# A change to a kernel

A Trainium2 kernel in raw Bass. Each change is traced through the code before it is run; then its result is given, and at the end why.

## The inputs

From the reference program:

~~~python
kernel_name = 'mk_conv_attn_hybrid_d2_conv_nchw512_r4_4c7895'
~~~

The reference program's inputs, by name, type and shape:

~~~text
x: float32 [4, 128, 16, 16]
L0_conv_wq: float32 [16, 128]
L0_conv_bq: float32 [16]
L0_conv_wk: float32 [16, 128]
L0_conv_bk: float32 [16]
L0_conv_wv: float32 [128, 128]
L0_conv_bv: float32 [128]
L0_conv_gamma: float32 [1]
L1_attn_Wk: float32 [128, 128]
L1_attn_Wq: float32 [128, 128]
L1_attn_Wv: float32 [128, 128]
L1_ffn_gate_w: float32 [8, 128]
L1_ffn_w1: float32 [8, 512, 128]
L1_ffn_b1: float32 [8, 512]
L1_ffn_w2: float32 [8, 128, 512]
L1_ffn_b2: float32 [8, 128]
~~~

## The kernel

This version passes the check below.

~~~python
import numpy as np
import concourse.bass as bass
from concourse import mybir
from concourse.alu_op_type import AluOpType as ALU
from contextlib import ExitStack
B, C, H, W = 4, 128, 16, 16
TOK = H * W
T = B * TOK
HALF = T // 2
NHALF = T // HALF
C8 = C // 8
QK = 32 + C8
HEADS, DK = 8, 16
E, HID = 8, 512
MT = HID // 128
W2N = 2
J = W // W2N
KQ, K4 = 4, 4
TILES = HALF // 128
EPS = 1e-5
GR, HR = 4, 4
BIG = 1e38
RSQRT_MAGIC = float(0x5F3759DF - (1 << 22))
ID0, AVG0, ONE0, MASK0, INDEX0, CONSTS = 0, 128, 256, 320, 323, 331
def hybrid_program(nc, x_in, x_kh_in_dram, convw, convb, bv, gamma, attw, gate, w12, b1, b2, consts, out):
    f32, f32r, i32 = mybir.dt.float32, mybir.dt.float32r, mybir.dt.int32
    ACT = mybir.ActivationFunctionType
    AX = mybir.AxisListType
    scratch = nc.dram_tensor("attn_scratch", (KQ, 128, K4 * J * W), f32, kind="Internal").ap()
    with ExitStack() as ctx:
        def sb(name, shape, dt=f32):
            return ctx.enter_context(nc.sbuf_tensor(name, shape, dt))
        def sem(name):
            return ctx.enter_context(nc.semaphore(name))
        cst = sb("cst", [128, CONSTS])
        ident, avg = cst[:, ID0:ID0 + 128], cst[:, AVG0:AVG0 + 128]
        ones_par = cst[:, ONE0:ONE0 + 64].rearrange("p (g c) -> p g c", g=2)
        lo_mask, hi_mask, row16 = (cst[:, c:c + 1] for c in (MASK0, MASK0 + 1, MASK0 + 2))
        index = cst[:, INDEX0:INDEX0 + E]
        convw_sb = sb("convw_sb", [128, QK + C])
        convb_sb = sb("convb_sb", [QK, 2])
        bv_sb = sb("bv_sb", [128, C])
        gamma_sb = sb("gamma_sb", [128, 1])
        attw_sb = sb("attw_sb", [128, 5 * 128])
        gate_sb = sb("gate_sb", [128, E])
        b2_sb = sb("b2_sb", [E, 128])
        raw = [sb(f"raw{s}", [128, 2 * HID]) for s in range(2)]
        b1c = [sb(f"b1c{s}", [128, MT]) for s in range(2)]
        wst = [[sb(f"wst{s}_{n}", [128, HID], f32r) for n in ("w1h", "w1l", "w2h", "w2l")] for s in range(2)]
        x_sb = sb("x_sb", [128, T])
        t1 = sb("t1", [128, T])
        t2 = sb("t2", [128, T])
        xn = sb("xn", [128, T])
        dev = sb("dev", [128, T])
        sq = sb("sq", [128, T])
        table = sb("table", [1, 2])
        combB = sb("combB", [128, NHALF, E, HALF])
        room = combB[:, :, :, :].rearrange("p a e t -> p (a e t)")
        A = room[:, 0:2048].rearrange("p (k j v) -> p k j v", k=W, j=J)
        S = room[:, 2048:4096].rearrange("p (q j k v) -> p q j k v", q=KQ, j=J, k=K4)
        AT = room[:, 4096:6144].rearrange("p (t n) -> p t n", t=2)
        vT = room[:, 6144:7168].rearrange("p (i c) -> p i c", c=C)
        x_kh = room[:, 7168:8192]
        cq = xn[0:C8, :]
        ck = dev[0:C8, :]
        nv, ny, na = (sb(n, [128, TILES]) for n in ("nv", "ny", "na"))
        cmax = sb("cmax", [128, KQ, J, K4])
        csum = sb("csum", [128, KQ, K4 * J])
        crcp = sb("crcp", [128, KQ, K4 * J])
        kh = [sb(f"kh{g}", [128, T], f32r) for g in range(2)]
        kl = [sb(f"kl{g}", [128, T], f32r) for g in range(2)]
        qh = [sb(f"qh{g}", [128, HALF], f32r) for g in range(2)]
        qs = [sb(f"qs{g}", [128, T], f32r) for g in range(2)]
        q1 = [sb(f"q1{g}", [128, T], f32r) for g in range(2)]
        vpad = sb("vpad", [128, T // 128, HEADS, 32])
        nmx = sb("nmx", [128, 2, T // 128, 128])
        probs = sb("probs", [128, 2, 4, 2, TOK])
        att = sb("att", [128, 2, TOK])
        g_top = sb("g_top", [128, TILES, 8])
        g_at = sb("g_at", [128, TILES, 8], mybir.dt.uint32)
        g_oh1 = sb("g_oh1", [128, TILES, E])
        g_oh2 = sb("g_oh2", [128, TILES, E])
        g_gap, g_exp, g_sum, g_rcp = (sb(n, [128, TILES]) for n in ("g_gap", "g_exp", "g_sum", "g_rcp"))
        comb = sb("comb", [128, NHALF, TILES, E])
        combT = sb("combT", [E, T])
        x2h = sb("x2h", [128, T], f32r)
        x2l = sb("x2l", [128, T], f32r)
        G = sb("G", [128, GR, HALF])
        hh = [sb(f"hh{i}", [128, HALF], f32r) for i in range(HR)]
        hl = [sb(f"hl{i}", [128, HALF], f32r) for i in range(HR)]
        part = sb("part", [128, 2, HALF])
        PS = ctx.enter_context(nc.psum_tensor("PS", [128, 8, 512], f32))
        x_in_s = [sem(f"x_in{p}") for p in range(NHALF)]
        x_kh_in, bv_in = sem("x_kh_in"), sem("bv_in")
        convw_in, attw_in, cst_in, w_in = sem("convw_in"), sem("attw_in"), sem("cst_in"), [sem(f"w_in{s}") for s in range(2)]
        whi1_ready, whi2_ready = sem("whi1_ready"), sem("whi2_ready")
        b1_in = [sem(f"b1_in{s}") for s in range(2)]
        proj_done, cq_ready, ck_ready = sem("proj_done"), sem("cq_ready"), sem("ck_ready")
        vT_done, vT_ready, energy_done = sem("vT_done"), sem("vT_ready"), sem("energy_done")
        cmax_ready, shifted, exp_ready = sem("cmax_ready"), sem("shifted"), sem("exp_ready")
        csum_ready, crcp_ready, A_ready = sem("csum_ready"), sem("crcp_ready"), sem("A_ready")
        A_out = [sem(f"A_out{i}") for i in range(KQ)]
        AT_in = [sem(f"AT_in{i}") for i in range(KQ)]
        conv_done, t1_ready = sem("conv_done"), sem("t1_ready")
        table_loaded = sem("table_loaded")
        mean_done, dev_ready, sq_ready = sem("mean_done"), sem("dev_ready"), sem("sq_ready")
        var_done, spread_done, rstd_ready, xn_ready = sem("var_done"), sem("spread_done"), sem("rstd_ready"), sem("xn_ready")
        qkv_done, hi_ready, lo_ready = sem("qkv_done"), sem("hi_ready"), sem("lo_ready")
        v_done, v_ready, vzero = sem("v_done"), sem("v_ready"), sem("vzero")
        raw_done, max_ready, q1_ready = sem("raw_done"), sem("max_ready"), sem("q1_ready")
        nmT_done, nmT_ready = sem("nmT_done"), sem("nmT_ready")
        score_done, prob_ready, pv_done = sem("score_done"), sem("prob_ready"), sem("pv_done")
        rcp_ready, att_ready, t2_ready = sem("rcp_ready"), sem("att_ready"), sem("t2_ready")
        logits_done, x2h_ready, x2l_ready = sem("logits_done"), sem("x2h_ready"), sem("x2l_ready")
        gstep, gap_ready, gexp_ready, comb_ready = sem("gstep"), sem("gap_ready"), sem("gexp_ready"), sem("comb_ready")
        onehot_ready, gsum_ready, grcp_ready = sem("onehot_ready"), sem("gsum_ready"), sem("grcp_ready")
        combT_done, combT_ready, bias_done, acc_ready = sem("combT_done"), sem("combT_ready"), sem("bias_done"), sem("acc_ready")
        combB_done, combB_ready = sem("combB_done"), sem("combB_ready")
        wlo1_ready, wlo2_ready, up_done, gelu_done = sem("wlo1_ready"), sem("wlo2_ready"), sem("up_done"), sem("gelu_done")
        hh_ready, hl_ready, down_done = sem("hh_ready"), sem("hl_ready"), sem("down_done")
        part_ready, acc_done, out_sent = sem("part_ready"), sem("acc_done"), sem("out_sent")
        block = ctx.enter_context(nc.Block())
        def cols(p):
            return slice(p * HALF, (p + 1) * HALF)
        RAW_SLOTS = [[(4, 5), (6, 7)], [(5,), (6,), (7,)]]
        SCORE_SLOTS = [[(0, 1), (2, 3)], [(4,), (5,), (6,)]]
        PV_BANK = [6, 7, 7, 7]
        SLOTS = [4 // len(RAW_SLOTS[p][0]) for p in range(NHALF)]
        def slots_before(p, n):
            return 4 * sum(SLOTS[:p]) + n * SLOTS[p]
        VISITS = NHALF * E
        LAG = 3
        FREE = 12
        WEIGH_LAG = 8
        MEAN_BANK = [0, 4, 4, 4]
        VAR_BANK = [1, 5, 5, 5]
        QK_BANK = [0, 1, 2, 3]
        V_BANK = [4, 6]
        U_BANK, Y_BANK, GATE_BANK = (0, 1), (2, 3), 4
        GATING = [0, 31]
        RAW0, RAW_STEPS, SCORES, UNIT_STEPS, ATTEND_LAST, NORM = 1, 12, 14, 3, 24, 28
        G_LOGITS, G_ORDER, G_EXP, G_WEIGHTS, G_ROWS, G_BIAS, G_SPREAD = 0, 1, 3, 3, 5, 6, 7
        LAST_UNIT = 7
        def raw_slots(n):
            n -= RAW0
            if n < 0 or n >= RAW_STEPS:
                return []
            slots = TILES * SLOTS[1]
            return [(TILES + r // SLOTS[1], r % SLOTS[1])
                    for r in range(n * slots // RAW_STEPS, (n + 1) * slots // RAW_STEPS)]
        def scores_unit(n):
            u, rest = divmod(n - SCORES, UNIT_STEPS)
            return 4 + u if rest == 0 and 0 <= u < 4 else None
        def attend_unit(n):
            return LAST_UNIT if n == ATTEND_LAST else scores_unit(n - UNIT_STEPS) if n < ATTEND_LAST else None
        def spread_experts(g):
            return range(E)[2 * (g - G_SPREAD):2 * (g - G_SPREAD + 1)] if g >= G_SPREAD else []
        @block.sync
        def _(sp):
            for p in range(NHALF):
                sp.dma_start(x_sb[:, cols(p)], x_in[:, cols(p)]).then_inc(x_in_s[p], 16)
            sp.dma_start(x_kh[:, :], x_kh_in_dram).then_inc(x_kh_in, 16)
            sp.dma_start(attw_sb[:, :], attw).then_inc(attw_in, 16)
            def visit_weights(k, s):
                e = k % E if isinstance(k, int) else k - E
                if not (isinstance(k, int) and k < 2):
                    sp.wait_ge(wlo2_ready, k - 1)
                sp.dma_start(raw[s][:, :], w12[bass.ds(e, 1), :, :].rearrange("a p n -> (a p) n")).then_inc(w_in[s], 16)
                if not (isinstance(k, int) and k < 2):
                    sp.wait_ge(gelu_done, MT * (k - 1))
                sp.dma_start(b1c[s][:, :], b1[bass.ds(e, 1), :, :].rearrange("a p n -> (a p) n")).then_inc(b1_in[s], 16)
            for k in range(2):
                visit_weights(k, k)
            for q in range(KQ):
                sp.wait_ge(A_ready, q + 1)
                sp.dma_start(scratch[q], A[:, q * K4:(q + 1) * K4, :, :].rearrange("p k j v -> p (k j v)"))\
                    .then_inc(A_out[q], 16)
            for q in range(KQ):
                sp.wait_ge(A_out[q], 16)
                src = scratch[q].rearrange("(bw h) (k r) -> (h k) bw r", h=H, k=K4)
                dst = AT[64 * (q % 2):64 * (q % 2) + 64, q // 2, :].rearrange("p (bw r) -> p bw r", bw=2 * B)
                sp.dma_start(dst, src).then_inc(AT_in[q], 16)
            for k in range(2, FREE):
                visit_weights(k, k % 2)
            with sp.Fori(FREE // 2, VISITS // 2) as i:
                for s in range(2):
                    visit_weights(2 * i + s, s)
            for p in range(NHALF):
                sp.wait_ge(acc_done, E * (p + 1))
                sp.dma_start(out[:, cols(p)], t2[:, cols(p)]).then_inc(out_sent, 16)
            sp.wait_ge(out_sent, 16 * NHALF)
        @block.gpsimd
        def _(pool):
            nc.gpsimd.memset(vpad[:, :, :, :], 0.0).then_inc(vzero, 1)
            nc.gpsimd.memset(nmx[:, :, :, :], 0.0).then_inc(vzero, 1)
            for q in range(KQ):
                pool.wait_ge(crcp_ready, q + 1)
                a = A[:, q * K4:(q + 1) * K4, :, :].rearrange("p k j v -> p (k j) v")
                nc.gpsimd.tensor_tensor(a, a, crcp[:, q, :].unsqueeze(2).broadcast_to([128, K4 * J, W]), ALU.mult)\
                    .then_inc(A_ready, 1)
            def low_weights(k, s, n):
                pool.wait_ge((whi1_ready, whi2_ready)[n], k + 1)
                nc.gpsimd.tensor_tensor(wst[s][2 * n + 1][:, :], raw[s][:, n * HID:(n + 1) * HID],
                                        wst[s][2 * n][:, :].bitcast(f32), ALU.subtract)\
                    .then_inc((wlo1_ready, wlo2_ready)[n], 1)
            def accumulate(k, s, p):
                pool.wait_ge(part_ready, k + 1)
                if isinstance(k, int) and k % E == 0:
                    pool.wait_ge(acc_ready, p + 1)
                if not (isinstance(k, int) and k == 0):
                    pool.wait_ge(acc_done, k)
                nc.gpsimd.tensor_tensor(t2[:, cols(p)], t2[:, cols(p)], part[:, s, :], ALU.add).then_inc(acc_done, 1)
            for k in range(2):
                low_weights(k, k, 0)
                low_weights(k, k, 1)
            for k in range(1, FREE):
                if k > 1:
                    low_weights(k, k % 2, 0)
                    low_weights(k, k % 2, 1)
                if k >= 3:
                    accumulate(k - 3, (k - 3) % 2, (k - 3) // E)
            for k in range(FREE, E + 4):
                low_weights(k, k % 2, 0)
                low_weights(k, k % 2, 1)
                accumulate(k - 3, (k - 3) % 2, (k - 3) // E)
            with pool.Fori((E + 4) // 2, VISITS // 2) as i:
                for s in range(2):
                    low_weights(2 * i + s, s, 0)
                    low_weights(2 * i + s, s, 1)
                    accumulate(2 * i + s - 3, 1 - s, 1)
            for k in range(VISITS - 3, VISITS):
                accumulate(k, k % 2, 1)
        @block.scalar
        def _(act):
            act.dma_start(convw_sb[:, :], convw).then_inc(convw_in, 16)
            act.dma_start(convb_sb[:, :], convb).then_inc(convw_in, 16)
            act.dma_start(bv_sb[:, :], bv.partition_broadcast(128)).then_inc(bv_in, 16)
            act.dma_start(gamma_sb[:, :], gamma.partition_broadcast(128)).then_inc(bv_in, 16)
            act.dma_start(cst[:, :], consts).then_inc(cst_in, 16)
            act.dma_start(gate_sb[:, :], gate).then_inc(cst_in, 16)
            act.dma_start(b2_sb[:, :], b2).then_inc(cst_in, 16)
            act.wait_ge(convw_in, 32)
            for p in range(NHALF):
                act.wait_ge(proj_done, p + 1)
                for b in range(2):
                    nc.scalar.activation(
                        cq[:, (2 * p + b) * TOK:(2 * p + b + 1) * TOK].rearrange("c (j w h) -> c h w j", j=J, w=W2N),
                        PS[0:C8, p, b * TOK:(b + 1) * TOK].rearrange("c (h w j) -> c h w j", h=H, w=W2N),
                        ACT.Identity, bias=convb_sb[0:C8, 0:1]).then_inc(cq_ready, 1)
            for q in range(KQ):
                act.wait_ge(shifted, q + 1)
                nc.scalar.activation(A[:, q * K4:(q + 1) * K4, :, :].rearrange("p k j v -> p j k v"), S[:, q],
                                     ACT.Exp).then_inc(exp_ready, 1)
            act.wait_ge(cst_in, 48)
            def load_table(function):
                nc.scalar.activation(table[0:1, 0:1], cst[0:1, 0:1], function).then_inc(table_loaded, 1)
            def norm_square(n):
                act.wait_ge(dev_ready, n + 1)
                nc.scalar.activation(sq[:, cols(n % 2)], dev[:, cols(n % 2)], ACT.Square).then_inc(sq_ready, 1)
            def high_weights(k, s, n):
                if n == 0:
                    act.wait_ge(w_in[s], 8 * (k - s) + 16)
                if not (isinstance(k, int) and k < 2):
                    act.wait_ge((up_done, down_done)[n], MT * (k - 1))
                nc.scalar.activation(wst[s][2 * n][:, :], raw[s][:, n * HID:(n + 1) * HID], ACT.Copy)\
                    .then_inc((whi1_ready, whi2_ready)[n], 1)
            def high_part(p, n):
                g = n % 2
                act.wait_ge(qkv_done, 4 * p + n + 1)
                if n < 2:
                    nc.scalar.activation(kh[g][:, cols(p)], PS[:, QK_BANK[n], :], ACT.Copy).then_inc(hi_ready, 1)
                else:
                    if p:
                        act.wait_ge(lo_ready, n + 1)
                    nc.scalar.activation(qh[g][:, :], PS[:, QK_BANK[n], :], ACT.Copy).then_inc(hi_ready, 1)
                    nc.scalar.activation(q1[g][:, cols(p)], PS[:, QK_BANK[n], :], ACT.Identity, scale=hi_mask,
                                         bias=row16).then_inc(q1_ready, 1)
            def exps(u, s):
                p = u // 4
                banks = SCORE_SLOTS[p][(SLOTS[p] * (u % 4) + s) % len(SCORE_SLOTS[p])]
                w = len(banks)
                act.wait_ge(score_done, slots_before(p, u % 4) + s + 1)
                if u >= 2:
                    act.wait_ge(pv_done, u - 1)
                nc.scalar.activation(probs[:, u % 2, w * s:w * s + w, :, :].rearrange("p a b c -> p (a b c)"),
                                     PS[:, banks[0]:banks[0] + w, :].rearrange("p a b -> p (a b)"), ACT.Exp,
                                     scale=DK ** -0.5).then_inc(prob_ready, 1)
            def gate_exp(p):
                act.wait_ge(gap_ready, p + 1)
                nc.scalar.activation(g_exp[:, :], g_gap[:, :], ACT.Exp).then_inc(gexp_ready, 1)
            def comb_copy(p, e):
                act.wait_ge(combB_done, p * E + e + 1)
                nc.scalar.activation(combB[:, p, e, :], PS[:, GATE_BANK, :], ACT.Copy).then_inc(combB_ready, 1)
            def gelu(n, k, s):
                if s % MT == 0:
                    act.wait_ge(b1_in[s // MT], 8 * (k - s // MT) + 16)
                act.wait_ge(up_done, n + 1)
                if not (isinstance(n, int) and n < GR):
                    act.wait_ge(hl_ready, n - GR + 1)
                bias = b1c[s // MT][:, s % MT:s % MT + 1]
                nc.scalar.activation(G[:, s % GR, :], PS[:, U_BANK[s % 2], :], ACT.Gelu, bias=bias)\
                    .then_inc(gelu_done, 1)
            for k in range(2):
                high_weights(k, k, 0)
                high_weights(k, k, 1)
            norm_square(0)
            load_table(ACT.Exp)
            for n in range(4):
                high_part(0, n)
            for u in range(4):
                for s in range(SLOTS[0]):
                    exps(u, s)
                if u == 0:
                    norm_square(1)
            high_part(1, 0)
            norm_square(2)
            for n in range(1, 4):
                high_part(1, n)
            load_table(ACT.Gelu)
            for n in range(MT * FREE):
                if scores_unit(n):
                    for s in range(SLOTS[1]):
                        exps(scores_unit(n), s)
                k = n // MT
                gelu(n, k, n % (2 * MT))
                if k and n % MT == 0:
                    high_weights(k + 1, (k + 1) % 2, 0)
                if k and n % MT == MT - 1:
                    high_weights(k + 1, (k + 1) % 2, 1)
                for p in range(NHALF):
                    g = n - GATING[p]
                    if g == G_EXP:
                        gate_exp(p)
                    for e in spread_experts(g):
                        comb_copy(p, e)
                if n == NORM:
                    norm_square(3)
            def gelus(i, last):
                for s in range(2 * MT):
                    k = 2 * i + s // MT
                    gelu(2 * MT * i + s, k, s)
                    if not (last and s >= MT):
                        if s % MT == 0:
                            high_weights(k + 1, 1 - s // MT, 0)
                        if s % MT == MT - 1:
                            high_weights(k + 1, 1 - s // MT, 1)
            with act.Fori(FREE // 2, VISITS // 2 - 1) as i:
                gelus(i, False)
            gelus(VISITS // 2 - 1, True)
        @block.vector
        def _(dve):
            dve.wait_ge(convw_in, 32)
            for p in range(NHALF):
                dve.wait_ge(proj_done, p + 1)
                nc.vector.tensor_scalar(ck[:, cols(p)], PS[32:QK, p, :], convb_sb[32:QK, 1:2], None, ALU.add)\
                    .then_inc(ck_ready, 1)
            dve.wait_ge(bv_in, 32)
            for i in range(2):
                dve.wait_ge(vT_done, i + 1)
                nc.vector.tensor_tensor(vT[:, 4 * i:4 * i + 4, :],
                                        PS[:, 4 + i, :].rearrange("p (a c) -> p a c", c=C),
                                        bv_sb[:, :].unsqueeze(1).broadcast_to([128, 4, C]), ALU.add).then_inc(vT_ready, 1)
            def shift(q):
                e = PS[:, q, :].rearrange("p (j k v) -> p j k v", j=J, k=K4)
                dve.wait_ge(energy_done, q + 1)
                nc.vector.tensor_reduce(cmax[:, q], e, AX.X, ALU.max).then_inc(cmax_ready, 1)
                dve.wait_ge(cmax_ready, q + 1)
                nc.vector.tensor_tensor(S[:, q], e, cmax[:, q].unsqueeze(3).broadcast_to([128, J, K4, W]),
                                        ALU.subtract).then_inc(shifted, 1)
            def sums(q):
                dve.wait_ge(exp_ready, q + 1)
                nc.vector.tensor_reduce(csum[:, q], A[:, q * K4:(q + 1) * K4, :, :].rearrange("p k j v -> p (k j) v"),
                                        AX.X, ALU.add).then_inc(csum_ready, 1)
                dve.wait_ge(csum_ready, q + 1)
                nc.vector.reciprocal(crcp[:, q], csum[:, q]).then_inc(crcp_ready, 1)
            shift(0)
            for q in range(1, KQ):
                shift(q)
                sums(q - 1)
            sums(KQ - 1)
            dve.wait_ge(cst_in, 48)
            def conv_add(p):
                dve.wait_ge(conv_done, 2 * (p + 1))
                if p == 0:
                    for q in range(NHALF):
                        dve.wait_ge(x_in_s[q], 16)
                nc.vector.scalar_tensor_tensor(
                    t1[:, cols(p)].rearrange("p (b n) -> p b n", b=2), PS[:, 4 + 2 * p:6 + 2 * p, 0:TOK],
                    gamma_sb[:, 0:1], x_sb[:, cols(p)].rearrange("p (b n) -> p b n", b=2),
                    ALU.mult, ALU.add).then_inc(t1_ready, 1)
            steps = [0]
            def then(ins):
                steps[0] += 1
                ins.then_inc(gstep, 1)
                dve.wait_ge(gstep, steps[0])
            def norm_dev(n):
                src = (t1, t2)[n // 2]
                dve.wait_ge(mean_done, n + 1)
                nc.vector.tensor_tensor(dev[:, cols(n % 2)], src[:, cols(n % 2)], PS[:, MEAN_BANK[n], :],
                                        ALU.subtract).then_inc(dev_ready, 1)
            def norm_rstd(n):
                dve.wait_ge(var_done, n + 1)
                then(nc.vector.tensor_scalar(nv[:, :], PS[:, VAR_BANK[n], 0:TILES], 0.5, 0.5 * EPS, ALU.mult, ALU.add))
                then(nc.vector.tensor_scalar(ny[:, :].bitcast(i32), nv[:, :].bitcast(i32), -0.5, RSQRT_MAGIC,
                                             ALU.mult, ALU.add))
                for k in range(3):
                    then(nc.vector.tensor_tensor(na[:, :], ny[:, :], ny[:, :], ALU.mult))
                    then(nc.vector.scalar_tensor_tensor(na[:, :], na[:, :], -1.0, nv[:, :], ALU.mult, ALU.mult))
                    last = nc.vector.scalar_tensor_tensor(ny[:, :], na[:, :], 1.5, ny[:, :], ALU.add, ALU.mult)
                    if k < 2:
                        then(last)
                last.then_inc(rstd_ready, 1)
            def norm_out(n):
                dve.wait_ge(spread_done, n + 1)
                nc.vector.tensor_tensor(xn[:, cols(n % 2)], dev[:, cols(n % 2)], PS[:, VAR_BANK[n], :],
                                        ALU.mult).then_inc(xn_ready, 1)
            def low_part(p, n):
                g = n % 2
                dve.wait_ge(hi_ready, 4 * p + n + 1)
                if n < 2:
                    nc.vector.tensor_tensor(kl[g][:, cols(p)], PS[:, QK_BANK[n], :], kh[g][:, cols(p)].bitcast(f32),
                                            ALU.subtract).then_inc(lo_ready, 1)
                else:
                    dve.wait_ge(q1_ready, 2 * p + g + 1)
                    nc.vector.scalar_tensor_tensor(qs[g][:, cols(p)], qh[g][:, :].bitcast(f32), lo_mask,
                                                   PS[:, QK_BANK[n], :], ALU.mult, ALU.add).then_inc(lo_ready, 1)
            def values(p):
                dve.wait_ge(v_done, p + 1)
                dst = vpad[:, TILES * p:TILES * (p + 1), :, :].rearrange("p t h c -> p (t h c)")\
                    .rearrange("p (th r) -> p th r", r=64)
                src = PS[:, V_BANK[p], :].rearrange("p (th r) -> p th r", r=32)
                for par in range(2):
                    nc.vector.tensor_copy(dst[:, :, 48 * par:48 * par + DK], src[:, :, DK * par:DK * (par + 1)])\
                        .then_inc(v_ready, 1)
            def raw_max(t, s):
                p = t // TILES
                n = slots_before(p, t % TILES) + s
                banks = RAW_SLOTS[p][(n - slots_before(p, 0)) % len(RAW_SLOTS[p])]
                w = len(banks)
                dve.wait_ge(raw_done, n + 1)
                cols16 = nmx[:, :, t, :].rearrange("p g (j c) -> p j g c", c=32)[:, w * s:w * s + w, :, DK]
                nc.vector.tensor_reduce(cols16, PS[:, banks[0]:banks[0] + w, :].rearrange("p b (g m) -> p b g m", g=2),
                                        AX.X, ALU.max, negate=True).then_inc(max_ready, 1)
            def max_rows(p):
                for g in range(2):
                    dve.wait_ge(nmT_done, 2 * p + g + 1)
                    nc.vector.tensor_tensor(kl[g][:, cols(p)], kl[g][:, cols(p)].bitcast(f32), PS[:, 4 + g, :],
                                            ALU.add).then_inc(nmT_ready, 1)
            def attend(b):
                tok = slice(b * TOK, (b + 1) * TOK)
                dve.wait_ge(pv_done, 2 * (b + 1))
                nc.vector.reciprocal(att[:, b % 2, :], PS[:, PV_BANK[b], TOK:2 * TOK]).then_inc(rcp_ready, 1)
                dve.wait_ge(rcp_ready, b + 1)
                nc.vector.tensor_tensor(att[:, b % 2, :], PS[:, PV_BANK[b], 0:TOK], att[:, b % 2, :], ALU.mult)                    .then_inc(att_ready, 1)
                dve.wait_ge(att_ready, b + 1)
                nc.vector.tensor_tensor(t2[:, tok], t1[:, tok], att[:, b % 2, :], ALU.add).then_inc(t2_ready, 1)
            def split_x2(p):
                dve.wait_ge(xn_ready, NHALF + p + 1)
                nc.vector.tensor_copy(x2h[:, cols(p)], xn[:, cols(p)]).then_inc(x2h_ready, 1)
                dve.wait_ge(x2h_ready, p + 1)
                nc.vector.tensor_tensor(x2l[:, cols(p)], xn[:, cols(p)], x2h[:, cols(p)].bitcast(f32), ALU.subtract)\
                    .then_inc(x2l_ready, 1)
            def spread(v):
                return v.unsqueeze(2).broadcast_to([128, TILES, E])
            def top_logits(p):
                dve.wait_ge(logits_done, p + 1)
                for t in range(TILES):
                    last = nc.vector.max(g_top[:, t, :], PS[:, GATE_BANK, t * E:(t + 1) * E])
                then(last)
            def top_experts(p):
                for t in range(TILES):
                    last = nc.vector.max_index(g_at[:, t, :], g_top[:, t, :], PS[:, GATE_BANK, t * E:(t + 1) * E])
                then(last)
                nc.vector.tensor_tensor(g_gap[:, :], g_top[:, :, 1], g_top[:, :, 0], ALU.subtract)\
                    .then_inc(gap_ready, 1)
                for k, onehot in enumerate((g_oh1, g_oh2)):
                    nc.vector.tensor_tensor(onehot[:, :, :], index.unsqueeze(1).broadcast_to([128, TILES, E]),
                                            spread(g_at[:, :, k]), ALU.is_equal).then_inc(onehot_ready, 1)
            def top_weights(p):
                dve.wait_ge(gexp_ready, p + 1)
                dve.wait_ge(onehot_ready, 2 * (p + 1))
                nc.vector.tensor_scalar(g_sum[:, :], g_exp[:, :], 1.0, None, ALU.add).then_inc(gsum_ready, 1)
                then(nc.vector.tensor_tensor(g_oh2[:, :, :], g_oh2[:, :, :], spread(g_exp[:, :]), ALU.mult))
                dve.wait_ge(gsum_ready, p + 1)
                nc.vector.reciprocal(g_rcp[:, :], g_sum[:, :]).then_inc(grcp_ready, 1)
                then(nc.vector.tensor_tensor(g_oh1[:, :, :], g_oh1[:, :, :], g_oh2[:, :, :], ALU.add))
                dve.wait_ge(grcp_ready, p + 1)
                nc.vector.tensor_tensor(comb[:, p], g_oh1[:, :, :], spread(g_rcp[:, :]), ALU.mult)\
                    .then_inc(comb_ready, 1)
            def comb_rows(p):
                dve.wait_ge(combT_done, p + 1)
                nc.vector.tensor_copy(combT[:, cols(p)], PS[0:E, GATE_BANK, :]).then_inc(combT_ready, 1)
            def bias_sum(p):
                dve.wait_ge(bias_done, p + 1)
                nc.vector.tensor_tensor(t2[:, cols(p)], t2[:, cols(p)], PS[:, GATE_BANK, :], ALU.add).then_inc(acc_ready, 1)
            def parts(n, s):
                dve.wait_ge(gelu_done, n + 1)
                if not (isinstance(n, int) and n < HR):
                    dve.wait_ge(down_done, n - HR + 1)
                nc.vector.tensor_copy(hh[s % HR][:, :], G[:, s % GR, :]).then_inc(hh_ready, 1)
                dve.wait_ge(hh_ready, n + 1)
                nc.vector.tensor_tensor(hl[s % HR][:, :], G[:, s % GR, :], hh[s % HR][:, :].bitcast(f32), ALU.subtract)\
                    .then_inc(hl_ready, 1)
            def weigh(k, s):
                dve.wait_ge(down_done, MT * (k + 1))
                if isinstance(k, int):
                    if k < 2:
                        dve.wait_ge(combB_ready, k + 1)
                    else:
                        dve.wait_ge(acc_done, k - 1)
                        dve.wait_ge(combB_ready, k + 1)
                    weights = combB[:, k // E, k % E, :]
                else:
                    dve.wait_ge(acc_done, k - 1)
                    weights = combB[:, 1, bass.ds(k - E, 1), :].rearrange("p a t -> p (a t)")
                nc.vector.tensor_tensor(part[:, s, :], PS[:, Y_BANK[s], :], weights, ALU.mult).then_inc(part_ready, 1)
            conv_add(0)
            norm_dev(0)
            conv_add(1)
            norm_rstd(0)
            norm_out(0)
            for n in range(4):
                low_part(0, n)
            dve.wait_ge(vzero, 2)
            values(0)
            for t in range(TILES):
                for s in range(SLOTS[0]):
                    raw_max(t, s)
            max_rows(0)
            norm_dev(1)
            norm_rstd(1)
            norm_out(1)
            attend(0)
            attend(1)
            low_part(1, 0)
            norm_dev(2)
            norm_rstd(2)
            norm_out(2)
            split_x2(0)
            for n in range(1, 4):
                low_part(1, n)
            values(1)
            for n in range(MT * FREE):
                for t, s in raw_slots(n):
                    raw_max(t, s)
                parts(n, n % (2 * MT))
                if n >= WEIGH_LAG and n % MT == 0:
                    k = (n - WEIGH_LAG) // MT
                    weigh(k, k % 2)
                for p in range(NHALF):
                    g = n - GATING[p]
                    if g == G_LOGITS:
                        top_logits(p)
                    if g == G_ORDER:
                        top_experts(p)
                    if g == G_WEIGHTS:
                        top_weights(p)
                    if g == G_ROWS:
                        comb_rows(p)
                    if g == G_BIAS:
                        bias_sum(p)
                if n == RAW0 + RAW_STEPS:
                    max_rows(1)
                if attend_unit(n - 1) in (5, 7):
                    attend(attend_unit(n - 1) // 2)
                if n == NORM:
                    norm_dev(3)
                if n == NORM + 1:
                    norm_rstd(3)
                if n == NORM + 2:
                    norm_out(3)
                    split_x2(1)
            with dve.Fori(FREE // 2, VISITS // 2) as i:
                for s in range(2 * MT):
                    parts(2 * MT * i + s, s)
                    if s % MT == 0:
                        weigh(2 * i + s // MT - WEIGH_LAG // MT, s // MT)
            for k in range(VISITS - WEIGH_LAG // MT, VISITS):
                weigh(k, k % 2)
        @block.tensor
        def _(pe):
            mm = nc.tensor.matmul
            pe.wait_ge(convw_in, 32)
            for p in range(NHALF):
                pe.wait_ge(x_in_s[p], 16)
                mm(PS[0:QK, p, :], convw_sb[:, 0:QK], x_sb[:, cols(p)], start=True, stop=True).then_inc(proj_done, 1)
            pe.wait_ge(x_kh_in, 16)
            for b in range(B):
                for kt in range(2):
                    i = 2 * b + kt
                    toks = x_kh[:, i * 128:(i + 1) * 128]
                    last = mm(PS[:, 4 + i // 4, (i % 4) * C:(i % 4 + 1) * C], toks, convw_sb[:, QK:QK + C],
                              start=True, stop=True)
                if b % 2:
                    last.then_inc(vT_done, 1)
            pe.wait_ge(cq_ready, B)
            pe.wait_ge(ck_ready, NHALF)
            for q in range(KQ):
                for j in range(J):
                    for b in range(B):
                        rows = cq[:, b * TOK + j * 32:b * TOK + (j + 1) * 32]
                        last = mm(PS[32 * b:32 * (b + 1), q, j * K4 * W:(j + 1) * K4 * W], rows,
                                  ck[:, b * TOK + q * K4 * W:b * TOK + (q + 1) * K4 * W], start=True, stop=True)
                last.then_inc(energy_done, 1)
            pe.wait_ge(vT_ready, 2)
            def conv_apply(b, kt):
                last = mm(PS[:, 4 + b, 0:TOK], vT[:, 2 * b + kt, :], AT[:, kt, b * TOK:(b + 1) * TOK],
                          start=(kt == 0), stop=(kt == 1))
                if kt:
                    last.then_inc(conv_done, 1)
            def norm_mean(n):
                p = n % 2
                pe.wait_ge((t1_ready, t2_ready)[n // 2], 2 * (p + 1) if n // 2 else p + 1)
                if n == 1:
                    pe.wait_ge(nmT_ready, 2)
                mm(PS[:, MEAN_BANK[n], :], avg, (t1, t2)[n // 2][:, cols(p)], start=True, stop=True)\
                    .then_inc(mean_done, 1)
            def norm_var(n):
                pe.wait_ge(sq_ready, n + 1)
                for t in range(TILES):
                    last = mm(PS[:, VAR_BANK[n], t:t + 1],
                              sq[:, n % 2 * HALF + t * 128:n % 2 * HALF + (t + 1) * 128], avg[:, 0:1],
                              start=True, stop=True)
                last.then_inc(var_done, 1)
            def norm_spread(n):
                pe.wait_ge(rstd_ready, n + 1)
                for t in range(TILES):
                    last = nc.tensor.transpose(PS[:, VAR_BANK[n], t * 128:(t + 1) * 128],
                                               ny[:, t:t + 1].broadcast_to([128, 128]), ident)
                last.then_inc(spread_done, 1)
            def project(p, n):
                if n == 0:
                    pe.wait_ge(xn_ready, p + 1)
                mm(PS[:, QK_BANK[n], :], attw_sb[:, n * 128:(n + 1) * 128], xn[:, cols(p)], start=True, stop=True)\
                    .then_inc(qkv_done, 1)
            def project_v(p):
                for t in range(TILES):
                    last = mm(PS[:, V_BANK[p], t * 128:(t + 1) * 128],
                              xn[:, p * HALF + t * 128:p * HALF + (t + 1) * 128],
                              attw_sb[:, 512:640], start=True, stop=True)
                last.then_inc(v_done, 1)
            def head_rows(j):
                return slice(32 * j, 32 * j + 32)
            def raw_scores(t, s):
                p, b = t // TILES, t // 2
                n = slots_before(p, t % TILES) + s
                if s == 0 and t % TILES == 0:
                    pe.wait_ge(lo_ready, 4 * (p + 1))
                    pe.wait_ge(v_ready, 2 * (p + 1))
                if n == 1:
                    pe.wait_ge(t1_ready, 2)
                slots = RAW_SLOTS[p]
                at = n - slots_before(p, 0)
                if at >= len(slots):
                    pe.wait_ge(max_ready, n - len(slots) + 1)
                banks = slots[at % len(slots)]
                for a, bank in enumerate(banks):
                    j = len(banks) * s + a
                    for g in range(2):
                        last = mm(PS[:, bank, g * TOK:(g + 1) * TOK], kh[g][head_rows(j), t * 128:(t + 1) * 128],
                                  qs[g][head_rows(j), b * TOK:(b + 1) * TOK], start=True, stop=True)
                last.then_inc(raw_done, 1)
            def max_transpose(p):
                pe.wait_ge(max_ready, slots_before(p, 4))
                if p:
                    pe.wait_ge(combB_ready, E)
                for g in range(2):
                    for t in range(TILES):
                        last = nc.tensor.transpose(PS[:, 4 + g, t * 128:(t + 1) * 128], nmx[:, g, TILES * p + t, :],
                                                   ident)
                    last.then_inc(nmT_done, 1)
            def scores(u, s):
                b, g, p = u // 2, u % 2, u // 4
                pe.wait_ge(nmT_ready, 4 if p else g + 1)
                n = slots_before(p, u % 4) + s
                if n - len(SCORE_SLOTS[p]) >= slots_before(p, 0):
                    pe.wait_ge(prob_ready, n - len(SCORE_SLOTS[p]) + 1)
                tok = slice(b * TOK, (b + 1) * TOK)
                slots = SCORE_SLOTS[p]
                banks = slots[(SLOTS[p] * (u % 4) + s) % len(slots)]
                for a, bank in enumerate(banks):
                    rows = head_rows(len(banks) * s + a)
                    for mt in range(2):
                        o = PS[:, bank, mt * TOK:(mt + 1) * TOK]
                        m = slice(b * TOK + mt * 128, b * TOK + (mt + 1) * 128)
                        mm(o, qs[g][rows, m], kh[g][rows, tok], start=True, stop=False)
                        last = mm(o, q1[g][rows, m], kl[g][rows, tok], start=False, stop=True)
                last.then_inc(score_done, 1)
            def attend(u, sums):
                b, g, p = u // 2, u % 2, u // 4
                if not sums:
                    pe.wait_ge(prob_ready, slots_before(p, u % 4 + 1))
                    if g == 0 and b >= 1 and PV_BANK[b] == PV_BANK[b - 1]:
                        pe.wait_ge(t2_ready, b)
                for mt in range(2):
                    for j in range(4):
                        wt = ones_par[:, g, :] if sums else vpad[:, 2 * b + mt, 2 * j + g, :]
                        last = mm(PS[head_rows(j), PV_BANK[b], sums * TOK:(sums + 1) * TOK], wt,
                                  probs[:, u % 2, j, mt, :], start=(not sums and g == 0 and mt == 0),
                                  stop=(g == 1 and mt == 1), skip_group_check=True)
                if sums:
                    last.then_inc(pv_done, 1)
            def logits(p):
                pe.wait_ge(xn_ready, NHALF + p + 1)
                for t in range(TILES):
                    last = mm(PS[:, GATE_BANK, t * E:(t + 1) * E], xn[:, p * HALF + t * 128:p * HALF + (t + 1) * 128],
                              gate_sb[:, :], start=True, stop=True)
                last.then_inc(logits_done, 1)
            def comb_rows(p):
                pe.wait_ge(comb_ready, p + 1)
                for t in range(TILES):
                    last = nc.tensor.transpose(PS[0:E, GATE_BANK, t * 128:(t + 1) * 128], comb[:, p, t, :], ident)
                last.then_inc(combT_done, 1)
            def bias_product(p):
                pe.wait_ge(combT_ready, p + 1)
                mm(PS[:, GATE_BANK, :], b2_sb[:, :], combT[:, cols(p)], start=True, stop=True).then_inc(bias_done, 1)
            def comb_spread(p, e):
                pe.wait_ge(*((combB_ready, p * E + e) if e else (acc_ready, p + 1)))
                for t in range(TILES):
                    last = nc.tensor.transpose(PS[:, GATE_BANK, t * 128:(t + 1) * 128],
                                               comb[:, p, t, e:e + 1].broadcast_to([128, 128]), ident)
                last.then_inc(combB_done, 1)
            def up(n, k, s):
                w, m = wst[s // MT], s % MT
                p = k // E if isinstance(k, int) else 1
                if m == 0:
                    pe.wait_ge(wlo1_ready, k + 1)
                if not (isinstance(n, int) and n < 2):
                    pe.wait_ge(gelu_done, n - 1)
                if isinstance(n, int) and n % (MT * E) == 0:
                    pe.wait_ge(x2l_ready, p + 1)
                if isinstance(n, int) and n == 0:
                    pe.wait_ge(lo_ready, 8)
                o, ms = PS[:, U_BANK[s % 2], :], slice(m * 128, (m + 1) * 128)
                mm(o, w[0][:, ms], x2h[:, cols(p)], start=True, stop=False)
                mm(o, w[0][:, ms], x2l[:, cols(p)], start=False, stop=False)
                mm(o, w[1][:, ms], x2h[:, cols(p)], start=False, stop=True).then_inc(up_done, 1)
            def down(n, k, s):
                w, m = wst[s // MT], s % MT
                if m == 0:
                    pe.wait_ge(wlo2_ready, k + 1)
                    if not (isinstance(k, int) and k < 2):
                        pe.wait_ge(part_ready, k - 1)
                pe.wait_ge(hl_ready, n + 1)
                o, ms = PS[:, Y_BANK[s // MT], :], slice(m * 128, (m + 1) * 128)
                mm(o, w[2][:, ms], hh[s % HR][:, :], start=(m == 0), stop=False)
                mm(o, w[3][:, ms], hh[s % HR][:, :], start=False, stop=False)
                mm(o, w[2][:, ms], hl[s % HR][:, :], start=False, stop=(m == MT - 1)).then_inc(down_done, 1)
            pe.wait_ge(cst_in, 48)
            for kt in range(2):
                pe.wait_ge(AT_in[2 * kt], 16)
                pe.wait_ge(AT_in[2 * kt + 1], 16)
                for b in range(2):
                    conv_apply(b, kt)
            for kt in range(2):
                conv_apply(2, kt)
            norm_mean(0)
            for kt in range(2):
                conv_apply(3, kt)
            norm_var(0)
            norm_spread(0)
            pe.wait_ge(attw_in, 16)
            for n in range(4):
                project(0, n)
            project_v(0)
            for t in range(TILES):
                for s in range(SLOTS[0]):
                    raw_scores(t, s)
            max_transpose(0)
            for s in range(SLOTS[0]):
                scores(0, s)
            for u in range(4):
                if u == 0:
                    norm_mean(1)
                if u == 1:
                    norm_var(1)
                if u == 2:
                    norm_spread(1)
                if u < 3:
                    for s in range(SLOTS[0]):
                        scores(u + 1, s)
                attend(u, 0)
                attend(u, 1)
            project(1, 0)
            project(1, 1)
            norm_mean(2)
            project(1, 2)
            norm_var(2)
            norm_spread(2)
            project(1, 3)
            project_v(1)
            for n in range(MT * FREE):
                for t, s in raw_slots(n):
                    raw_scores(t, s)
                if scores_unit(n):
                    for s in range(3):
                        scores(scores_unit(n), s)
                up(n, n // MT, n % (2 * MT))
                if scores_unit(n):
                    scores(scores_unit(n), 3)
                for p in range(NHALF):
                    g = n - GATING[p]
                    if g == G_LOGITS:
                        logits(p)
                    if g == G_ROWS:
                        comb_rows(p)
                    if g == G_BIAS:
                        bias_product(p)
                    for e in spread_experts(g)[:1]:
                        comb_spread(p, e)
                if n == RAW0 + RAW_STEPS:
                    max_transpose(1)
                if n == NORM:
                    norm_mean(3)
                if n == NORM + 1:
                    norm_var(3)
                if n >= LAG:
                    down(n - LAG, (n - LAG) // MT, (n - LAG) % (2 * MT))
                for p in range(NHALF):
                    for e in spread_experts(n - GATING[p])[1:]:
                        comb_spread(p, e)
                if attend_unit(n):
                    attend(attend_unit(n), 0)
                    attend(attend_unit(n), 1)
                if n == NORM + 2:
                    norm_spread(3)
            with pe.Fori(FREE // 2, VISITS // 2) as i:
                for s in range(2 * MT):
                    up(2 * MT * i + s, 2 * i + s // MT, s)
                    back = (s - LAG) % (2 * MT)
                    down(2 * MT * i + s - LAG, 2 * i + (s - LAG) // MT, back)
            for n in range(MT * VISITS - LAG, MT * VISITS):
                down(n, n // MT, n % (2 * MT))
def kernel(**inputs):
    import concourse.bacc as bacc
    from concourse.bass_utils import run_bass_kernel_spmd
    a = {k: np.asarray(v) for k, v in inputs.items()}
    def by_parity(w):
        w = w.reshape(C, HEADS // 2, 2, 1, DK).transpose(0, 2, 1, 3, 4)
        return np.broadcast_to(w, (C, 2, HEADS // 2, 2, DK)).reshape(C, 256)
    consts = np.zeros((128, CONSTS), np.float32)
    consts[:, ID0:ID0 + 128] = np.eye(128)
    consts[:, AVG0:AVG0 + 128] = 1.0 / C
    consts[:, ONE0:ONE0 + DK] = 1.0
    consts[:, ONE0 + 32 + DK:ONE0 + 64] = 1.0
    consts[:, MASK0] = np.where(np.arange(128) % 32 < DK, 0.0, -1.0)
    consts[:, MASK0 + 1] = np.arange(128) % 32 < DK
    consts[:, MASK0 + 2] = np.arange(128) % 32 == DK
    consts[:, INDEX0:INDEX0 + E] = np.arange(E)
    arrays = {
        "x": a["x"].reshape(B, C, TOK).transpose(1, 0, 2).reshape(C, T),
        "x_kh": a["x"].reshape(B, C, H, KQ, K4).transpose(1, 0, 3, 2, 4).reshape(C, T),
        "convw": np.concatenate([a["L0_conv_wq"].T, np.zeros((C, 32 - C8), np.float32), a["L0_conv_wk"].T,
                                 a["L0_conv_wv"].T], axis=1),
        "convb": np.stack([np.pad(a["L0_conv_bq"], (0, 32)), np.pad(a["L0_conv_bk"], (32, 0))], axis=1),
        "bv": a["L0_conv_bv"],
        "gamma": a["L0_conv_gamma"],
        "attw": np.concatenate([by_parity(a["L1_attn_Wk"]), by_parity(a["L1_attn_Wq"]), a["L1_attn_Wv"]], axis=1),
        "gate": a["L1_ffn_gate_w"].T,
        "w12": np.concatenate([a["L1_ffn_w1"].transpose(0, 2, 1),
                               a["L1_ffn_w2"].reshape(E, C, MT, 128).transpose(0, 3, 2, 1).reshape(E, 128, HID)],
                              axis=2),
        "b1": a["L1_ffn_b1"].reshape(E, MT, 128).transpose(0, 2, 1),
        "b2": a["L1_ffn_b2"],
        "consts": consts,
    }
    arrays = {k: np.ascontiguousarray(v) for k, v in arrays.items()}
    nc = bacc.Bacc("TRN2", target_bir_lowering=False, num_devices=1)
    args = [nc.dram_tensor(k, v.shape, mybir.dt.from_np(v.dtype), kind="ExternalInput").ap()
            for k, v in arrays.items()]
    out = nc.dram_tensor("out", (C, T), mybir.dt.float32, kind="ExternalOutput").ap()
    hybrid_program(nc, *args, out)
    r = run_bass_kernel_spmd(nc, [arrays], core_ids=[0])
    return r.results[0]["out"].reshape(C, B, H, W).transpose(1, 0, 2, 3)
~~~

## The check

Each version is built for the chip and then run in the instruction-level simulator with its race detector on. The run must end, and the outputs must be finite and agree with the reference within bounds. A version can fail by a data race, a semaphore race, a deadlock, NaN or inf, wrong values, a read of memory that it has not written, or a refusal by the build. The simulator fills memory that was never written with NaN and refuses most reads of bytes that still belong to an earlier tile.

## Change 1, to the kernel above

~~~diff
--- before.py
+++ after.py
@@ -312,8 +312,8 @@
                     exps(u, s)
                 if u == 0:
                     norm_square(1)
+            norm_square(2)
             high_part(1, 0)
-            norm_square(2)
             for n in range(1, 4):
                 high_part(1, n)
             load_table(ACT.Gelu)
@@ -333,7 +333,7 @@
                         gate_exp(p)
                     for e in spread_experts(g):
                         comb_copy(p, e)
-                if n == NORM:
+                if n == NORM + 1:
                     norm_square(3)
             def gelus(i, last):
                 for s in range(2 * MT):
@@ -532,8 +532,8 @@
             norm_out(1)
             attend(0)
             attend(1)
+            norm_dev(2)
             low_part(1, 0)
-            norm_dev(2)
             norm_rstd(2)
             norm_out(2)
             split_x2(0)
@@ -543,6 +543,8 @@
             for n in range(MT * FREE):
                 for t, s in raw_slots(n):
                     raw_max(t, s)
+                if n == NORM + 1:
+                    norm_dev(3)
                 parts(n, n % (2 * MT))
                 if n >= WEIGH_LAG and n % MT == 0:
                     k = (n - WEIGH_LAG) // MT
@@ -563,11 +565,9 @@
                     max_rows(1)
                 if attend_unit(n - 1) in (5, 7):
                     attend(attend_unit(n - 1) // 2)
-                if n == NORM:
-                    norm_dev(3)
-                if n == NORM + 1:
+                if n == NORM + 2:
                     norm_rstd(3)
-                if n == NORM + 2:
+                if n == NORM + 3:
                     norm_out(3)
                     split_x2(1)
             with dve.Fori(FREE // 2, VISITS // 2) as i:
@@ -781,11 +781,11 @@
                         scores(u + 1, s)
                 attend(u, 0)
                 attend(u, 1)
+            norm_mean(2)
             project(1, 0)
+            norm_var(2)
             project(1, 1)
-            norm_mean(2)
             project(1, 2)
-            norm_var(2)
             norm_spread(2)
             project(1, 3)
             project_v(1)
@@ -812,7 +812,7 @@
                     max_transpose(1)
                 if n == NORM:
                     norm_mean(3)
-                if n == NORM + 1:
+                if n == NORM + 2:
                     norm_var(3)
                 if n >= LAG:
                     down(n - LAG, (n - LAG) // MT, (n - LAG) % (2 * MT))
@@ -822,7 +822,7 @@
                 if attend_unit(n):
                     attend(attend_unit(n), 0)
                     attend(attend_unit(n), 1)
-                if n == NORM + 2:
+                if n == NORM + 3:
                     norm_spread(3)
             with pe.Fori(FREE // 2, VISITS // 2) as i:
                 for s in range(2 * MT):
~~~

### Trace

1. Hunks, in order.
 - ACT: `norm_square(2)` goes ahead of `high_part(1, 0)` (sq cols 0, dev_ready, sq_ready).
 - ACT: `norm_square(3)` moves from n=28 to n=29.
 - DVE: `norm_dev(2)` goes ahead of `low_part(1, 0)` (bank 4, dev cols 0).
 - DVE: `norm_dev(3)` moves to the front of n=29.
 - DVE: `norm_rstd(3)` moves to n=30, and `norm_out(3)` with `split_x2(1)` to n=31.
 - PE: `norm_mean(2)` goes before `project(1, 0)`, and `norm_var(2)` between projects 0 and 1 (banks 4 and 5).
 - PE: `norm_var(3)` moves to n=30 and `norm_spread(3)` to n=31.

2. Can the early `norm_mean(2)` overwrite bank 4 while it is being read? The last bank-4 reader is `norm_dev(1)`. It raises dev_ready to 2, ACT's square raises sq_ready to 2, and PE passed that in `norm_var(1)`. The mean also waits t2_ready >= 2, which `attend(0)` and `attend(1)` supply from pv_done 2 and 4, both raised by PE before this point. Ordered and reachable.

3. Bank 5 for `norm_var(2)`: its last reader is `norm_out(1)`, which raises xn_ready to 2. `project(1, 0)` still comes first and holds `pe.wait_ge(xn_ready, p + 1)` with p=1, so the write follows the read.

4. Is there a cycle around norm 2? PE mean gives mean_done 3; DVE `norm_dev(2)`, now without `low_part(1, 0)` in front, gives dev_ready 3; ACT `norm_square(2)` gives sq_ready 3; PE var gives var_done 3. Meanwhile project 0 gives qkv_done 5, ACT `high_part(1, 0)` gives hi_ready 5, and DVE `low_part(1, 0)` then reaches `norm_rstd(2)`. PE issues projects 1 and 2, whose only wait was at n=0, and waits rstd_ready 3. Every link has an earlier supplier.

5. Overwrites in norm 2: dev cols 0 was last read by `norm_out(0)`, and its xn_ready reached PE before later work that DVE has waited on. sq cols 0 was read by PE's `norm_var(0)`; DVE waited var_done 1 before its later dev_ready increments, and ACT waits dev_ready 3. `norm_out(2)` overwrites xn cols 0, while the second-half projections read cols 1. Bank 5's next PE use is the raw scores at n=1, behind `logits(0)` waiting xn_ready 3.

6. Norm 3, n=28 to 30. At n=28 PE writes bank 4 through `norm_mean(3)`, after t2_ready 4 from the attend that DVE runs at n=25 (`attend_unit(24)` is 7). At n=29 DVE opens with `norm_dev(3)`, dev_ready 4; ACT squares after its gelu of n=29. At n=30 PE `norm_var(3)` waits sq_ready 4, which ACT supplies, and DVE `norm_rstd(3)` at the end of n=30 takes var_done 4 and raises rstd_ready to 4. No gate work for either half falls on n=28, 29 or 30: g for p=0 is 28 to 30 and `spread_experts` gives empty slices, and for p=1 g is negative. This part advances.

7. Does anything at n=31 need norm 3 already finished? `GATING = [0, 31]` and `G_LOGITS` = 0 are unchanged, so p=1 gives g=0 at n=31. In PE's body the gating loop runs `logits(1)`, whose first line is `pe.wait_ge(xn_ready, NHALF + p + 1)`, value 4. Only `norm_out` increments xn_ready, once per n; norms 0, 1 and 2 give 3. The fourth needs `norm_out(3)`, which opens with `dve.wait_ge(spread_done, n + 1)`, value 4. That increment comes from PE's `norm_spread(3)`, now under `if n == NORM + 3`, the last statement of n=31 and so behind `logits(1)` on the same in-order queue. PE therefore waits for its own later instruction.

8. Could DVE escape anyhow? At n=31 DVE runs `top_logits(1)` before the `NORM + 3` branch, and that waits logits_done 2, which `logits(1)` must supply. DVE is stuck ahead of `norm_out(3)` too, a second closure of the same cycle. Before the change, `norm_spread(3)` and `norm_out(3)` sat at n=30, just ahead of these waits.

9. Could an early race come first? Between n=28 and n=31 bank 4 holds the mean, read by `norm_dev(3)` under mean_done, with no other writer before `logits(1)`. Bank 5 was left by scores ending at n=23, whose prob_ready PE waited for before the last attend. `norm_out(3)` never runs. Nothing unordered appears in the moved code.

10. Weighing: the norm 2 moves hold. The norm 3 moves push the spread past the logits that consume its result, with python-unrolled n=31 and fixed counts, so the stall happens on every schedule. The forecast is a hang with PE on xn_ready at 3 wanting 4, and DVE on logits_done at 1 wanting 2.

Verdict before the run: it deadlocks (chance of passing: 2 in 100).

### Result

The version deadlocked.

~~~text
DeadlockException: Deadlock detected!
simulate(): machine quiescent with 27 timeline(s) still parked — deadlock:
  Core 0: DVE waits for PE, PE waits for DVE.
  The program has branches, so an instruction said to be still to come may never run.
  Core 0: DVE is stuck at 
~~~

## Trying a fix

Steps 7 and 8 found it: `logits(1)` waits xn_ready 4 and `top_logits(1)` waits logits_done 2, matching "DVE waits for PE, PE waits for DVE"; the stuck instructions are cut off. `GATING = [0, 31]` must become 32, shifting every second-half gate step and keeping change 1 whole.

~~~diff
--- before.py
+++ after.py
@@ -138,5 +138,5 @@
         V_BANK = [4, 6]
         U_BANK, Y_BANK, GATE_BANK = (0, 1), (2, 3), 4
-        GATING = [0, 31]
+        GATING = [0, 32]
         RAW0, RAW_STEPS, SCORES, UNIT_STEPS, ATTEND_LAST, NORM = 1, 12, 14, 3, 24, 28
         G_LOGITS, G_ORDER, G_EXP, G_WEIGHTS, G_ROWS, G_BIAS, G_SPREAD = 0, 1, 3, 3, 5, 6, 7
~~~

Norm 3 now ends at n=31, before `logits(1)` and `top_logits(1)` at n=32; `up(32)` also finds `split_x2(1)` done. The spreads run at n=39 to 42, inside 48 unrolled steps. `weigh(8)` at n=40 needs the copy from n=39. The unguarded weights in the loop still follow the n=42 copies through later gelu_done counts. The remaining risk is a tight count around n=39 or a hidden race in the norm 2 moves. Chance of passing: 90 in 100.

The patched version passed the check.

The pass confirms that one trip more between the norm 3 steps and the second-half gate steps removes the circular wait; the patched version was not run on a chip. It cures the fault and keeps every hunk of change 1. It gives up a trip of slack: the first second-half copy now comes at n=39, for `weigh(8)` at n=40. The constant 32 is not the only cure: by the code, `norm_spread(3)` and `norm_out(3)` ahead of the gate steps within n=31 would also open the circle, but no run tried it.

## Why change 1 failed

The deciding rule is in the code: each engine takes its blocking waits in program order, so a wait ahead of the instruction that leads to its own increment cannot be met. In the passing kernel `norm_spread(3)` and `norm_out(3)` stood at n=30, one trip before the logits. A chip would hang too, since no other instruction raises either semaphore; the Trainium skill's page "Debugging Trainium Hangs" names unsatisfiable semaphore waits as a cause.

The trace in hindsight. The forecast of a deadlock was right. Step 7 decided it and step 8 found the DVE half; both hold on recounting. The failing run by itself settles only that DVE and PE wait on each other. The patched version keeps the norm 2 moves of steps 2 to 5 and the norm 3 moves unchanged, and it passed, so the simulator found no race or stall in them together. No run tested a hunk alone, and for a chip their ordering rests on the code.

To carry over. When a pipeline stage is moved later in an unrolled loop shared by several engines, compare its new trip, and its place within that trip, with the first trip that waits on its result, on each engine's queue.
